# A change to a kernel

A Trainium2 kernel in raw Bass. Each change is traced through the code before it is run; then its result is given, and at the end why.

## The inputs

From the reference program:

~~~python
kernel_name = 'mk_gnn_resnorm_d4_gnn_r8_4a4dd9'
~~~

The reference program's inputs, by name, type and shape:

~~~text
x: float32 [6250, 128]
src: int32 [106250]
dst: int32 [106250]
edge_attr_64: float32 [106250, 64]
node_vec: float32 [6250]
L0_gnn_Wrel1: float32 [512, 128]
L0_gnn_brel1: float32 [512]
L0_gnn_Wroot1: float32 [512, 128]
L0_gnn_g1: float32 [512]
L0_gnn_b1: float32 [512]
L0_gnn_Wrel2: float32 [512, 512]
L0_gnn_brel2: float32 [512]
L0_gnn_Wroot2: float32 [512, 512]
L0_gnn_g2: float32 [512]
L0_gnn_b2: float32 [512]
L0_gnn_Wcls: float32 [128, 512]
L0_gnn_bcls: float32 [128]
L1_gnn_W1: float32 [128, 128]
L1_gnn_b1: float32 [128]
L1_gnn_W2: float32 [128, 128]
L3_gnn_Wl: float32 [128, 128]
L3_gnn_bl: float32 [128]
L3_gnn_Wr: float32 [128, 128]
L3_gnn_br: float32 [128]
L3_gnn_We: float32 [64, 128]
L3_gnn_att: float32 [4, 32]
L3_gnn_bias_out: float32 [128]
L3_gnn_gn_weight: float32 [128]
L3_gnn_gn_bias: float32 [128]
L3_gnn_gn_mean_scale: float32 [128]
~~~

## The kernel

This version passes the check below. Parts that the changes do not touch are left out, as marked.

~~~python
import concourse.bass as bass
from concourse import mybir
from contextlib import ExitStack
F32 = mybir.dt.float32
BF16 = mybir.dt.bfloat16
I32 = mybir.dt.int32
ALU = mybir.AluOpType
ACT = mybir.ActivationFunctionType
AX = mybir.AxisListType
N = 6250
E = 106250
F = 128
# ... lines 13 to 18 left out
P = 128
NT = -(-N // P)
NTP = NT + NT % 2
# ... lines 22 to 45 left out
EPS = 1e-5
W = 2 * F + 1
def wait(eng, sem, value):
    if isinstance(value, int) and value <= 0:
        return
    eng.wait_ge(sem, value)
def turns(eng, body, n, last=0):
    body(0)
    with eng.Fori(1, n) as it:
        body(it)
class Memory:
    def __init__(self, nc, ctx):
        self.nc, self.ctx, self.sems = nc, ctx, []
# ... lines 59 to 63 left out
    def sb(self, name, shape, dt=F32):
        return self.ctx.enter_context(self.nc.sbuf_tensor(name, shape, dt))
    def bank(self, name):
        return self.ctx.enter_context(self.nc.psum_tensor(name, [P, 512], F32))
    def sem(self, name):
        self.sems.append(self.nc.alloc_semaphore(name))
        return self.sems[-1]
def bc_last(ap, n):
    return ap.unsqueeze(2).broadcast_to([ap.shape[0], ap.shape[1], n])
def bc_mid(ap, n):
    return ap.unsqueeze(1).broadcast_to([ap.shape[0], n, ap.shape[1]])
# ... lines 75 to 106 left out
        s_x = m.sem("s_x")
# ... lines 108 to 115 left out
        s_tr = m.sem("s_tr")
# ... lines 117 to 223 left out
                def link(ins):
                    step(ins)
                    v.wait_ge(s_v, done)
# ... lines 227 to 289 left out
def max_pass(nc, g, tag, table, acc, clear=False):
    with ExitStack() as ctx:
# ... lines 292 to 315 left out
        s_go = m.sem(f"s_go{tag}")
# ... lines 317 to 338 left out
        with nc.Block() as block:
# ... lines 340 to 358 left out
                def body(it):
                    for h in range(2):
                        if not isinstance(it, int):
                            s.wait_ge(s_run, it * NG - NG + 2 * h + 2)
                        rows = g.d0flat[bass.ds(it * (U * P) + h * (U * P // 2), U * P // 2)]
                        s.dma_start(reset[:, h, :], rows.partition_broadcast(P)).then_inc(s_rst[h], 16)
                    if clear:
                        s.dma_start(g.M[bass.ds(it * P, P), 0:NT * P], zero[:, :]).then_inc(s_clear, 16)
# ... lines 367 to 415 left out
            def _(t):
# ... lines 417 to 438 left out
                def positions(G, q):
                    t.load(regs, g.T[0:1, bass.ds(G * GS, GS)])
                    T = [t.snap(r, min_val=0, max_val=NT - 1) for r in regs]
# ... lines 442 to 447 left out
                def body(it):
                    for q in range(NG):
                        G = it * NG + q
                        positions(G, q)
                        for lag, stage in ((3, select), (1, transposed), (2, back)):
                            if not (isinstance(it, int) and q < lag):
                                stage(G - lag, (q - lag) % NG)
# ... lines 455 to 484 left out
                def add(G, q, k, T):
                    if k == 0:
                        wait(v, s_sel, G + 1)
                    wait(v, s_acc, G * GS + k)
                    to = acc[:, bass.ds(T[k] * P, P)]
                    v.tensor_tensor(to, to, sel[q % 2][:, k * P:(k + 1) * P], ALU.add).then_inc(s_acc, 1)
# ... lines 491 to 546 left out
                def body(it):
                    for q in range(NG):
                        step(it, q)
# ... lines 550 to 552 left out
class Events:
    def __init__(self, sem, names):
        self.sem, self.names = sem, names
    def value(self, it, name, j):
        return it * (2 * len(self.names)) + 2 * self.names.index(name) + j + 1
    def wait(self, eng, it, name, j):
        eng.wait_ge(self.sem, self.value(it, name, j))
class Chain:
    def __init__(self, eng, sem, it, per):
        self.eng, self.sem, self.base, self.per, self.n = eng, sem, it * per, per, 0
    def link(self, ins):
        self.n += 1
        ins.then_inc(self.sem, 1)
        self.eng.wait_ge(self.sem, self.base + self.n)
    def end(self):
        assert self.n == self.per, (self.n, self.per)
# ... lines 569 to 575 left out
    ready = ch.n
# ... lines 577 to 580 left out
def root_of_variance(block, ready, s, var, s_root):
    @block.scalar
    def _(e):
        e.wait_ge(s, ready)
        e.activation(var[:, :], var[:, :], ACT.Sqrt).then_inc(s_root, 1)
HALF_TILES = NTP // 2
HT = -(-ET // NTP)
# ... lines 588 to 590 left out
def layer0(nc, g, a, tag, first, second):
    with ExitStack() as ctx:
        m = Memory(nc, ctx)
        KD = DH // P
        sb = lambda name, shape: m.sb(name + tag, shape)
# ... lines 596 to 602 left out
        xs, xT = sb("xs", [P, 2, F]), sb("xT", [P, 2, P])
        low, finite = sb("low", [P, 2, P]), sb("finite", [P, 2, P])
# ... lines 605 to 611 left out
        st, mv = sb("st", [P, 3, 2, 6]), sb("mv", [P, 3, 2, 2])
        root = sb("root", [P, 3, 2])
        tr = [m.bank(f"tr{tag}{j}") for j in range(2)]
        big = [m.bank(f"big{tag}{j}") for j in range(2)]
        small = [m.bank(f"small{tag}{j}") for j in range(2)]
        s_w = m.sem("s_w" + tag)
        s_load = [m.sem(f"s_load{tag}{j}") for j in range(2)]
        s_store = [m.sem(f"s_store{tag}{j}") for j in range(2)]
        s_chain = m.sem("s_chain" + tag)
        s_go = m.sem("s_go" + tag)
# ... lines 622 to 633 left out
        LINKS = 2 * ((2 + 6) * first + 2 * second + (6 + 6 + 1) * second)
# ... lines 635 to 641 left out
        with nc.Block() as block:
            @block.sync
            def _(s):
                for to, of in loads:
                    s.dma_start(to, of).then_inc(s_w, 16)
                def body(it):
                    for j in range(2):
                        T = it * 2 + j
# ... lines 650 to 776 left out
                    def norm(j, i, x, root_of):
                        act.wait(v, it, root_of, j)
                        ch.link(v.reciprocal(mv[:, i, j, 1:2], root[:, i, j:j + 1]))
                        ch.link(v.tensor_scalar(x, x, mv[:, i, j, 0:1], mv[:, i, j, 1:2], ALU.subtract, ALU.mult))
# ... lines 781 to 831 left out
def first_layer(nc, g, a):
# ... lines 833 to 836 left out
    with ExitStack() as ctx:
# ... lines 838 to 841 left out
        rows, rest = m.sb("biasb", [3, 2 * DH + F]), m.sb("biasrestb", [3, 2, 2 * DH + F])
        part = m.sb("biaspartb", [3, 3, 2 * DH + F], BF16)
# ... lines 844 to 846 left out
        xs, xT = m.sb("xsb", [P, 2, F]), m.sb("xTb", [P, 2, P])
        low, agg = m.sb("lowb", [P, 2, P]), m.sb("aggb", [P, 2, P])
# ... lines 849 to 851 left out
        st, mv = m.sb("stb", [P, 3, 2, 6]), m.sb("mvb", [P, 3, 2, 2])
        root, off = m.sb("rootb", [P, 3, 2]), m.sb("offb", [P, 2, 2])
        keyb, equal = m.sb("keyb", [P, 2, (HT + 2) * P]), m.sb("equalb", [P, 4, WIN])
        cntf, move = m.sb("cntfb", [P, HT]), m.sb("moveb", [P, HT], I32)
        tr = [m.bank(f"trb{j}") for j in range(2)]
        big = [[m.bank(f"bigb{i}{j}") for j in range(2)] for i in range(2)]
        small = [m.bank(f"smallb{j}") for j in range(2)]
        s_w, s_go, s_row = m.sem("s_wb"), m.sem("s_gob"), m.sem("s_rowb")
# ... lines 860 to 870 left out
        s_chain = {n: m.sem(f"s_chain{n}b") for n in "xabcd"}
        LINKS = {"x": 1, "a": 6, "b": 6, "c": 8, "d": 2}
# ... lines 873 to 880 left out
        bias = [(rows[:, row1], a["L0_gnn_brel1"].partition_broadcast(3)),
                (rows[:, row2], a["L0_gnn_brel2"].partition_broadcast(3)),
                (rows[:, rowc], a["L0_gnn_bcls"].partition_broadcast(3))]
# ... lines 884 to 886 left out
        J = range(2)
# ... lines 888 to 898 left out
        with nc.Block() as block:
            @block.gpsimd
            def _(p):
                for b in range(PUT1):
                    p.wait_ge(s_cv, (b + 1) * 4)
                    p.sem_inc(s_go, 1)
                    put_edges(p, g, b)
            @block.sync
            def _(s):
                for to, of in bias:
                    s.dma_start(to, of).then_inc(s_row, 16)
                for to, of in loads:
                    s.dma_start(to, of).then_inc(s_w, 16)
                def body(it):
                    for i in range(2):
                        if not isinstance(it, int):
                            s.wait_ge(s_cnt, (it * 2 + i - 1) * HT)
                        s.dma_start(keyb[:, i, :], g.keyrow.rearrange("k e -> (k e)")[
                            bass.ds((it * 2 + i) * (HT * P), (HT + 2) * P)].partition_broadcast(P)).then_inc(s_kb[i], 16)
                turns(s, body, HALF_TILES)
# ... lines 919 to 1038 left out
            def _(v):
# ... lines 1040 to 1057 left out
                def body(x, a, b, c, d):
# ... lines 1059 to 1115 left out
                    if d is not None:
                        for j in J:
                            pe_d.wait(v, d, "x12", j)
                            to = g.yflat[:, bass.ds((d * 2 + j) * F, F)]
# ... lines 1120 to 1156 left out
            def _(v):
                v.memset(half[:, :, :], 0.5).then_inc(s_half, 1)
            @block.sync
            def _(s):
                s.wait_ge(s_half, 1)
                for q in range(DH // F):
                    s.dma_start(g.hq[q][:, F:2 * F].rearrange("(t p) f -> p t f", p=P), half[:, :, :]).then_inc(s_out, 16)
                    s.dma_start(g.hq[q][0:N, 2 * F:2 * F + 1], a["node_vec"].unsqueeze(1)).then_inc(s_out, 16)
                s.wait_ge(s_out, 32 * (DH // F))
# ... lines 1166 to 1170 left out
            def _(s):
                s.dma_start(g.agg2[q, :, :], g.accT).then_inc(s_k, 16)
                s.wait_ge(s_k, 16)
def all_have_equal(nc, g):
    CH = 512
    chunks = [(lo, min(CH, N - lo)) for lo in range(0, N, CH)]
    with ExitStack() as ctx:
        m = Memory(nc, ctx)
        high = m.sb("high", [P, N])
# ... lines 1180 to 1201 left out
            def _(t):
                for c, (lo, n) in enumerate(chunks):
                    t.wait_ge(s_v, max(1, c))
                    t.matmul(shown[c % 2][:, 0:n], g.ones[:, :], high[:, lo:lo + n], start=True, stop=True
                             ).then_inc(s_t, 1)
def sum_pass(nc, g, tag, table, acc):
    with ExitStack() as ctx:
# ... lines 1209 to 1213 left out
        s_idx, s_go = m.sem(f"s_idx{tag}"), m.sem(f"s_go{tag}")
# ... lines 1215 to 1218 left out
        with nc.Block() as block:
# ... lines 1220 to 1251 left out
            def _(v):
# ... lines 1253 to 1259 left out
                def add(G, q):
                    v.load(regs, g.T[0:1, bass.ds(G * GS, GS)])
                    T = [v.snap(r, min_val=0, max_val=NT - 1) for r in regs]
                    wait(v, s_sel, G + 1)
                    for k in range(GS):
                        wait(v, s_acc, G * GS + k)
                        to = acc[:, bass.ds(T[k] * FN, FN)]
# ... lines 1267 to 1282 left out
def finish1(nc, g, tag):
    with ExitStack() as ctx:
        m = Memory(nc, ctx)
        mean, var = m.sb("mean1" + tag, [P, NTP]), m.sb("var1" + tag, [P, NTP])
        acc = g.acc[:, :].rearrange("p (t f) -> p t f", f=FN)
        s, s_root = m.sem("s_fin1" + tag), m.sem("s_root1" + tag)
        ready = []
        with nc.Block() as block:
            @block.vector
            def _(v):
                ch = Chain(v, s, 0, 0)
                ch.link(v.tensor_copy(g.deg[:, :], acc[:, :, F]))
                ch.link(v.tensor_tensor(g.y[:, :, :], g.y[:, :, :], bc_last(g.deg[:, :], F), ALU.mult))
                ch.link(v.tensor_tensor(g.xflat, g.xflat, g.yflat, ALU.add))
                ch.link(v.tensor_tensor(g.x[:, :, :], g.x[:, :, :], acc[:, :, 0:F], ALU.add))
                ready.append(nodes_layernorm(v, ch, g.x[:, :, :], g.y[:, :, :], mean[:, :], var[:, :], s_root))
            root_of_variance(block, ready[0], s, var, s_root)
CHAINS = 8
def scatter_pass(nc, g):
    HP = U * P // 2
    with ExitStack() as ctx:
# ... lines 1304 to 1312 left out
        before = m.sb("before2", [P, GS])
# ... lines 1314 to 1331 left out
        s_add = [m.sem(f"s_add2{i}") for i in range(CHAINS)]
        s_go = m.sem("s_go2")
        LK = 4
        with nc.Block() as block:
            @block.gpsimd
            def _(p):
# ... lines 1338 to 1340 left out
                p.affine_select(out=lower[:, :], in_=lower[:, :], compare_op=ALU.is_gt, fill=0.0,
                                base=0, pattern=[[-1, P]], channel_multiplier=1).then_inc(s_ini, 1)
# ... lines 1343 to 1362 left out
            def _(s):
# ... lines 1364 to 1366 left out
                def body(it):
                    for h in range(2):
                        if not isinstance(it, int):
                            s.wait_ge(s_same, it * NG - NG + 2 * h + 2)
                        at = bass.ds(it * (U * P) + h * HP, HP)
                        s.dma_start(dstb[:, h, :], g.drelflat[at].partition_broadcast(P)).then_inc(s_b[h], 16)
                        s.dma_start(srcb[:, h, :], g.srcflat[at].partition_broadcast(P)).then_inc(s_b[h], 16)
# ... lines 1374 to 1380 left out
                def body(it):
                    for q in range(NG):
                        G = it * NG + q
                        wait(s, s_v, G + 1)
                        wait(s, s_s, G - 1)
                        s.activation(val[:, q % 2, :], vps[q % 2][:, :], ACT.Copy).then_inc(s_vc, 1)
                        if not (isinstance(it, int) and q < 1):
                            sums(G - 1, (q - 1) % NG)
# ... lines 1389 to 1391 left out
            def _(t):
# ... lines 1393 to 1401 left out
                def body(it):
                    for q in range(NG):
                        G = it * NG + q
                        t.load(regs, g.T[0:1, bass.ds(G * GS, GS)])
                        T = [t.snap(r, min_val=0, max_val=NT - 1) for r in regs]
# ... lines 1407 to 1457 left out
        part = [m.sb(f"part{i}", [P, NTP, F]) for i in range(2)]
# ... lines 1459 to 1461 left out
            def _(y):
                for c in range(CHAINS):
                    wait(y, s, c - 1)
                    y.dma_start(part[c % 2][:, :, :], g.sums[c][0:NP, :].rearrange("(t p) f -> p t f", p=P)
                                ).then_inc(s_ld[c % 2], 16)
            @block.vector
            def _(v):
                ch = Chain(v, s, 0, 0)
                for c in range(CHAINS):
                    v.wait_ge(s_ld[c % 2], 16 * (c // 2 + 1))
                    ch.link(v.tensor_tensor(g.x[:, :, :], g.x[:, :, :], part[c % 2][:, :, :], ALU.add))
def dense_tables(nc, g, a):
    with ExitStack() as ctx:
# ... lines 1475 to 1485 left out
        high = m.sb("high_t", [P, KB, P])
        key = m.sb("key_t", [P, KB, P])
        edge = m.sb("edge_t", [P, 2, P])
        first, after = m.sb("first_t", [P, KB]), m.sb("after_t", [P, KB])
# ... lines 1490 to 1492 left out
        tr = [m.bank(f"trt{i}") for i in range(2)]
        badp = m.bank("badp")
        s_ini, s_ld = m.sem("s_init_t"), m.sem("s_ldt")
        s_v, s_tr, s_cp = m.sem("s_vt"), m.sem("s_trt"), m.sem("s_cpt")
        s_bad, s_out = m.sem("s_badt"), m.sem("s_outt")
        full = ET // P * P
        with nc.Block() as block:
            @block.gpsimd
            def _(p):
# ... lines 1502 to 1510 left out
                p.affine_select(out=g.earlier[:, :], in_=g.earlier[:, :], compare_op=ALU.is_gt, fill=1.0,
                                base=P // 2, pattern=[[-1, 2 * P]], channel_multiplier=1).then_inc(s_ini, 1)
# ... lines 1513 to 1539 left out
            def _(t):
                t.wait_ge(s_v, 18)
                i = 0
                for b in range(KB):
                    for of in (key, src_f, dst_f):
                        wait(t, s_cp, i - 1)
                        t.transpose(tr[i % 2][:, 0:P], of[:, b, :], g.ident[:, :]).then_inc(s_tr, 1)
                        i += 1
                t.matmul(badp[:, 0:1], g.ones[:, :], bad[:, :], start=True, stop=True).then_inc(s_bad, 1)
# ... lines 1549 to 1593 left out
def dense_sum(nc, g):
    WC = 2
    CH = NT // WC
    PAIRS = CH // 2
    assert NT == WC * CH + 1 and CH == 2 * PAIRS
    BANKS = 2 * WC
    with ExitStack() as ctx:
# ... lines 1601 to 1603 left out
        part = 7
        rest = m.sb("rests", [P, 2, part, F])
        mat = m.sb("mats", [P, 2, NT, WC * P], BF16)
        tmp, z = m.sb("tmp_ds", [P, BANKS, F]), m.sb("z_ds", [P, BANKS, F])
        st, mv = m.sb("st_ds", [P, BANKS, 6]), m.sb("mv_ds", [P, BANKS, 2])
        root = m.sb("root_ds", [P, BANKS])
        ps = [m.bank(f"pss{i}") for i in range(BANKS)]
        s_ld = [m.sem(f"s_lds{i}") for i in range(2)]
        s_x, s_pe, s_add = m.sem("s_x_ds"), m.sem("s_pe_ds"), m.sem("s_add_ds")
        s_var, s_root, s_chain = m.sem("s_var_ds"), m.sem("s_root_ds"), m.sem("s_chain_ds")
        s_go = m.sem("s_go_ds")
        SPLIT = 4 * NT // part + 2
        with nc.Block() as block:
            @block.gpsimd
            def _(p):
                for b in range(PUT1, PUTS):
                    put_edges(p, g, b)
            @block.sync
            def _(s):
                for c in range(CH + 1):
                    w = min(WC, NT - c * WC)
                    wait(s, s_pe, (c - 1) * WC)
                    need = [s.value_load(g.need[0:1, c, i:i + 1], min_val=16 * PUT, max_val=16 * PUT * (PUTS // 2))
                            for i in range(2)]
                    for i in range(2):
                        s.wait_ge(g.s_put[i], need[i])
                        s.sem_inc(s_go, 1)
# ... lines 1631 to 1633 left out
            def _(t):
                def tile(S, b, k):
                    wait(t, s_add, S - BANKS + 1)
                    for T in range(NT):
                        if isinstance(S, int) and S == 0 and T % part == 0:
                            t.wait_ge(s_x, 2 + 4 * (T // part + 1))
# ... lines 1640 to 1642 left out
                def body(it):
                    for b in range(2):
                        t.wait_ge(s_ld[b], 16 * (it + 1))
                        for k in range(WC):
                            tile((it * 2 + b) * WC + k, b, k)
                turns(t, body, PAIRS)
                t.wait_ge(s_ld[0], 16 * (PAIRS + 1))
                tile(CH * WC, 0, 0)
            @block.scalar
            def _(e):
                def one(S, i):
                    e.wait_ge(s_var, S + 1)
                    e.activation(root[:, i:i + 1], mv[:, i, 1:2], ACT.Sqrt).then_inc(s_root, 1)
                def body(it):
                    for i in range(BANKS):
                        one(it * BANKS + i, i)
                turns(e, body, PAIRS)
                one(PAIRS * BANKS, 0)
            @block.vector
            def _(v):
                n = 0
                def link(ins):
                    nonlocal n
                    ins.then_inc(s_x, 1)
                    n += 1
                link(v.memset(x3[:, :, 3 * F:3 * F + 1], 1.0))
                link(v.memset(g.deg[:, NT:NTP], 0.0))
                for c in range(NT // part):
                    at = slice(c * part, (c + 1) * part)
                    r = rest[:, c % 2, :, :]
                    hi, mid, lo = (x3[:, at, i * F:(i + 1) * F] for i in range(3))
                    link(v.tensor_copy(hi, x2[:, at, :]))
                    v.wait_ge(s_x, n)
                    link(v.tensor_tensor(r, x2[:, at, :], hi, ALU.subtract))
                    v.wait_ge(s_x, n)
                    link(v.tensor_copy(mid, r))
                    v.wait_ge(s_x, n)
                    link(v.tensor_tensor(lo, r, mid, ALU.subtract))
                v.wait_ge(s_x, n)
                assert n == SPLIT
                LINKS = 8
                def add(ch, S, i):
                    to, of = g.xflat[:, bass.ds(S * F, F)], g.yflat[:, bass.ds(S * F, F)]
                    v.wait_ge(s_pe, S + 1)
                    v.tensor_copy(g.deg[:, bass.ds(S, 1)], ps[i][:, 3 * F:3 * F + 1]).then_inc(s_chain, 1)
                    ch.n += 1
                    ch.link(v.tensor_tensor(tmp[:, i, :], to, ps[i][:, 0:F], ALU.add))
                    ch.link(v.tensor_tensor(tmp[:, i, :], tmp[:, i, :], ps[i][:, F:2 * F], ALU.add))
                    v.tensor_tensor(tmp[:, i, :], tmp[:, i, :], ps[i][:, 2 * F:3 * F], ALU.add).then_inc(s_add, 1)
                    v.wait_ge(s_add, S + 1)
                    ch.link(v.scalar_tensor_tensor(out=z[:, i, :], in0=of, scalar=g.deg[:, bass.ds(S, 1)], in1=tmp[:, i, :],
                                                   op0=ALU.mult, op1=ALU.add))
                    ch.link(v.bn_stats(st[:, i, :], z[:, i, :]))
                    v.sem_inc(s_go, 1)
                    ch.link(v.bn_aggr(mv[:, i, :], st[:, i, :]))
                    v.tensor_scalar(mv[:, i, 1:2], mv[:, i, 1:2], EPS, None, ALU.add).then_inc(s_var, 1)
                def norm(ch, S, i):
                    to = g.xflat[:, bass.ds(S * F, F)]
                    v.wait_ge(s_root, S + 1)
                    ch.link(v.reciprocal(mv[:, i, 1:2], root[:, i:i + 1]))
                    ch.link(v.tensor_scalar(to, z[:, i, :], mv[:, i, 0:1], mv[:, i, 1:2], ALU.subtract, ALU.mult))
                def body(it):
                    ch = Chain(v, s_chain, it, BANKS * LINKS)
                    if isinstance(it, int):
                        ch.base, ch.n = -2, 2
                    else:
                        ch.base = it * (BANKS * LINKS) - 2
                    for i in range(BANKS):
                        S = it * BANKS + i
                        if i or not isinstance(it, int):
                            norm(ch, S - 1, (i - 1) % BANKS)
                        add(ch, S, i)
                turns(v, body, PAIRS)
                ch = Chain(v, s_chain, 0, 0)
                ch.base = PAIRS * BANKS * LINKS - 2
                norm(ch, CH * WC - 1, BANKS - 1)
                add(ch, CH * WC, 0)
                norm(ch, CH * WC, 0)
def dense_pass(nc, g):
    WC = 4
    CH = NT // WC
    PAIRS = CH // 2
    assert NT == WC * CH + 1 and CH == 2 * PAIRS
    with ExitStack() as ctx:
        m = Memory(nc, ctx)
        x3 = m.sb("x3d", [P, NT, 3, F], BF16)
        part = 7
        rest = m.sb("restd", [P, 2, part, F])
# ... lines 1731 to 1737 stand in the diff
                def load(c, b, w):
                    s.dma_start(mat[:, b, :, 0:w * P],
                                g.M[0:NT * P, bass.ds(c * (WC * P), w * P)].rearrange("(t p) s -> p t s", p=P)
                                ).then_inc(s_ld[b], 16)
                def body(it):
                    for b in range(2):
                        wait(s, s_pe, (it * 2 + b - 1) * WC)
                        load(it * 2 + b, b, WC)
                load(0, 0, WC)
                load(1, 1, WC)
                with s.Fori(1, PAIRS) as it:
                    for b in range(2):
                        s.wait_ge(s_pe, (it * 2 + b - 1) * WC)
                        load(it * 2 + b, b, WC)
                s.wait_ge(s_pe, (CH - 1) * WC)
                load(CH, 0, 1)
            @block.tensor
            def _(t):
                t.wait_ge(s_x, 4 * NT // part)
                def tile(S, b, k):
                    wait(t, s_add, S - 3)
                    for T in range(NT):
                        ins = t.matmul(ps[k][:, 0:3 * F], mat[:, b, T, k * P:(k + 1) * P],
                                       x3[:, T, :, :].rearrange("p i f -> p (i f)"), start=T == 0, stop=T == NT - 1)
                    ins.then_inc(s_pe, 1)
                def body(it):
                    for b in range(2):
                        t.wait_ge(s_ld[b], 16 * (it + 1))
                        for k in range(WC):
                            tile((it * 2 + b) * WC + k, b, k)
                turns(t, body, PAIRS)
                t.wait_ge(s_ld[0], 16 * (PAIRS + 1))
                tile(CH * WC, 0, 0)
            @block.vector
            def _(v):
                n = 0
                def link(ins):
                    nonlocal n
                    ins.then_inc(s_x, 1)
                    n += 1
                for c in range(NT // part):
                    at = slice(c * part, (c + 1) * part)
                    r = rest[:, c % 2, :, :]
                    link(v.tensor_copy(x3[:, at, 0, :], g.x[:, at, :]))
                    v.wait_ge(s_x, n)
                    link(v.tensor_tensor(r, g.x[:, at, :], x3[:, at, 0, :], ALU.subtract))
                    v.wait_ge(s_x, n)
                    link(v.tensor_copy(x3[:, at, 1, :], r))
                    v.wait_ge(s_x, n)
# ... lines 1787 to 1900 stand in the diff
        m = Memory(nc, ctx)
        ring = m.sb("ring3", [P, NG, GS, F])
        idx = m.sb("idx3", [P, U3], I32)
        dstb = m.sb("dstb3", [P, 2, HP])
        eaT = m.sb("eaT3", [DE, NG, GS, P])
        apartT = m.sb("apartT3", [P, GS * P])
        hotT = m.sb("hotT3", [P, 2, GS * P], BF16)
        z = m.sb("z3", [P, 2, GS * F])
        leaky = m.sb("leaky3", [P, 2, GS * F])
        weighted = m.sb("weighted3", [P, 2, GS * F])
        nodes = m.sb("minus_p3", [P, 1])
        zps = [m.bank(f"zps3{i}") for i in range(2)]
# ... lines 1913 to 1922 left out
        s_w = m.sem("s_wt3")
        s_sc = m.sem("s_sc3")
        s_go = m.sem("s_go3")
# ... lines 1926 to 1928 left out
        with nc.Block() as block:
            @block.gpsimd
            def _(p):
                def body(it):
                    for q in range(NG3):
                        G, c = it * NG3 + q, q % NG
                        if q % NG == 0:
                            p.wait_ge(s_idx, it * 2 + q // NG + 1)
                            p.sem_inc(s_go, 1)
                        if not (isinstance(it, int) and q < NG):
                            p.wait_ge(s_zd, G - NG + 1)
                            p.sem_inc(s_go, 1)
                            p.wait_ge(s_rows[c], 16 * slot(it, q))
                            p.sem_inc(s_go, 1)
# ... lines 1943 to 1976 left out
            def _(s):
                s.wait_ge(s_ini, 1)
                def body(it):
                    for q in range(NG3):
# ... lines 1981 to 1989 left out
                        s.activation(hotT[:, c, :], apartT[:, :], ACT.Relu, scale=-1.0, bias=1.0).then_inc(s_hotT, 1)
                turns(s, body, TURNS3)
            @block.tensor
            def _(t):
                regs = [t.alloc_register(f"v3{j}") for j in range(GS)]
                def body(it):
                    for q in range(NG3):
                        G, c, b = it * NG3 + q, q % NG, q % 2
                        t.load(regs, g.T[0:1, bass.ds(G * GS, GS)])
                        T = [t.snap(r, min_val=0, max_val=NT - 1) for r in regs]
# ... lines 2000 to 2011 left out
            def _(v):
# ... lines 2013 to 2017 left out
                def heads(it, q):
                    G = it * NG3 + q
                    wait(v, s_w, G + 1)
                    to = g.score[:, :].rearrange("p (c h j) -> p c h j", h=HEADS, j=BLK)[:, GS * q:GS * (q + 1), :, bass.ds(it, 1)]
# ... lines 2022 to 2024 left out
                def step(it, q, new=True):
# ... lines 2026 to 2038 left out
                    if new:
                        wait(v, s_zd, G + 1)
                        wait(v, s_w, G - 1)
                        v.scalar_tensor_tensor(out=leaky[:, b, :], in0=z[:, b, :], scalar=0.2, in1=z[:, b, :],
                                               op0=ALU.mult, op1=ALU.max).then_inc(s_lk, 1)
                    if new:
                        wait(v, s_lk, G + 1)
                        wait(v, s_sc, G - 1)
                        v.tensor_tensor(weighted[:, b, :].rearrange("p (k f) -> p k f", k=GS),
                                        leaky[:, b, :].rearrange("p (k f) -> p k f", k=GS), bc_mid(g.att[:, :], GS),
                                        ALU.mult).then_inc(s_w, 1)
                def body(it):
                    for q in range(NG3):
                        step(it, q)
                turns(v, body, TURNS3)
                step(TURNS3, 0, False)
def segment_weights(nc, g):
    with ExitStack() as ctx:
# ... lines 2057 to 2059 left out
        S = m.sb("S6", [HJ, LEN])
# ... lines 2061 to 2134 left out
            def _(s):
                for h in range(HEADS):
                    s.dma_start(reset[h * BLK:(h + 1) * BLK, 0:LEN],
                                g.d0row[0:SPX, :].rearrange("(j c) e -> j (c e)", c=U3)).then_inc(s_rst, 16)
# ... lines 2139 to 2177 left out
def weighted_pass(nc, g, a):
    with ExitStack() as ctx:
# ... lines 2180 to 2195 left out
        with nc.Block() as block:
# ... lines 2197 to 2253 left out
            def _(v):
# ... lines 2255 to 2257 left out
                def add(G, q):
                    v.load(regs, g.T[0:1, bass.ds(G * GS, GS)])
                    T = [v.snap(r, min_val=0, max_val=NT - 1) for r in regs]
                    wait(v, s_o, G + 1)
                    for k in range(GS):
                        wait(v, s_out, G * GS + k)
                        to = g.out[:, bass.ds(T[k] * FX, FX)]
                        v.tensor_tensor(to, to, ops[q % 2][k // 2][:, (k % 2) * FX:(k % 2 + 1) * FX], ALU.add
                                        ).then_inc(s_out, 1)
                def body(it):
                    for q in range(NG3):
                        G, c = it * NG3 + q, q % NG
                        wait(v, s_o, G - NG + 1)
                        v.tensor_tensor(hot[:, c, :, :], bc_mid(g.iota_n[:, :], GS),
                                        bc_last(g.drel[:, bass.ds(G * GS, GS)], P), ALU.is_equal).then_inc(s_hot, 1)
                        if not (isinstance(it, int) and q < 2):
                            add(G - 2, (q - 2) % NG)
# ... lines 2275 to 2277 left out
def node_tail(nc, g, a):
    GT = 4
    groups = [(lo, min(GT, NTP - lo)) for lo in range(0, NTP, GT)]
    n = len(groups)
    assert NT % GT == 1 and NTP == NT + 1
    with ExitStack() as ctx:
# ... lines 2284 to 2288 left out
        part = m.sb("partn", [P, 2, GT * F])
# ... lines 2290 to 2292 left out
        neg, var, root = m.sb("negn", [P, NTP]), m.sb("varn", [P, NTP]), m.sb("rootn", [P, NTP])
        tr = [m.bank(f"trl{j}") for j in range(2)]
        zp = [m.bank(f"zl{j}") for j in range(2)]
        mp, vp = m.bank("mpn"), m.bank("vpn")
        s_es, s_tr, s_lT, s_zp = m.sem("s_esn"), m.sem("s_trn"), m.sem("s_lTn"), m.sem("s_zpn")
# ... lines 2298 to 2301 left out
        s_xr, s_neg, s_var, s_ve, s_root = m.sem("s_xrn"), m.sem("s_negn"), m.sem("s_varn"), m.sem("s_ven"), m.sem("s_rootn")
        s_rec, s_fin, s_st, s_go = m.sem("s_recn"), m.sem("s_finn"), m.sem("s_stn"), m.sem("s_gon")
# ... lines 2304 to 2311 left out
        with nc.Block() as block:
            @block.vector
            def _(v):
# ... lines 2315 to 2400 left out
                def normal(i):
# ... lines 2402 to 2405 left out
                    for k in range(w):
                        T = lo + k
# ... lines 2408 to 2415 left out
            def _(t):
                def product(i):
                    lo, w = groups[i]
                    t.wait_ge(s_lT, i + 1)
                    wait(t, s_z, i - 1)
                    for k in range(w):
                        ins = t.matmul(zp[i % 2][:, k * F:(k + 1) * F], lT[:, i % 2, k * P:(k + 1) * P], g.We[:, :],
                                       start=True, stop=True)
                    ins.then_inc(s_zp, 1)
# ... lines 2425 to 2444 left out
            def _(e):
# ... lines 2446 to 2462 left out
                for i, (lo, w) in enumerate(groups):
                    e.wait_ge(s_neg, i + 1)
                    for k in range(w):
                        T = lo + k
                        ins = e.activation(part[:, i % 2, k * F:(k + 1) * F], flat(g.xflat, T, 1), ACT.Square,
                                           bias=neg[:, T:T + 1], accum_out=var[:, T:T + 1])
                    ins.then_inc(s_var, 1)
# ... lines 2470 to 2473 left out
            def _(p):
                def sums(i):
                    lo, w = groups[i]
                    p.tensor_tensor(flat(g.xr, lo, w), flat(g.xr, lo, w), flat(g.xl, lo, w), ALU.add).then_inc(s_x0, 1)
# ... lines 2478 to 2480 left out
                for i, (lo, w) in enumerate(groups):
                    p.wait_ge(s_lk, i + 1)
                    at = lk[:, i % 2, 0:w * F].rearrange("p (t f) -> p t f", f=F)
                    p.tensor_tensor(at, at, bc_mid(g.att[:, :], w), ALU.mult).then_inc(s_at, 1)
# ... lines 2485 to 2491 left out
                for i, (lo, w) in enumerate(groups):
                    p.wait_ge(s_sc, i + 1)
                    rows = flat(zf, lo, w).rearrange("p (t f) -> p t f", f=F)
                    p.tensor_tensor(rows, rows, bc_mid(g.vec["gn_bias"][:, :], w), ALU.add).then_inc(s_gb, 1)
            @block.sync
            def _(s):
                for i, (lo, w) in enumerate(groups):
                    s.wait_ge(s_fin, i + 1)
                    if lo + w <= NT - 1:
                        s.dma_start(out[lo * P:(lo + w) * P, :].rearrange("(t p) f -> p t f", p=P),
                                    g.x[:, lo:lo + w, :]).then_inc(s_st, 16)
                    else:
                        s.dma_start(out[(NT - 1) * P:N, :], g.x[0:N - (NT - 1) * P, NT - 1, :]).then_inc(s_st, 16)
                s.wait_ge(s_st, 16 * n)
def layer3(nc, g, a):
    with ExitStack() as ctx:
        m = Memory(nc, ctx)
        g.We, g.att = m.sb("We", [DE, F]), m.sb("att", [P, F])
        s_w = m.sem("s_we")
        with nc.Block() as block:
            @block.sync
            def _(s):
                s.dma_start(g.We[:, :], a["L3_gnn_We"][:, :]).then_inc(s_w, 16)
                s.dma_start(g.att[:, :], a["L3_gnn_att"].rearrange("h c -> (h c)").partition_broadcast(P)).then_inc(s_w, 16)
                s.wait_ge(s_w, 32)
# ... lines 2517 to 2523 left out
                    g.xr3 = Memory(nc, cr).sb("xr3", [P, NTP * 3 * F], BF16)
# ... lines 2525 to 2535 left out
def build(nc, a):
# ... lines 2537 to 2555 left out
    g.xl_rows = dram("xl_rows", (NP, F))
    g.xr_rows = dram("xr_rows", (NP, F))
    g.rows = dram("xl_of_steps", (SPX, P, F))
    with ExitStack() as ctx:
        ctx.enter_context(nc.allow_non_contiguous_dma(reason="columns of positions and node tiles, a few thousand words"))
# ... lines 2561 to 2570 left out
        g.ident = m.sb("ident", [P, P])
        g.lack = m.sb("lack_i", [P, 1], I32)
        g.deg = m.sb("deg", [P, NTP])
        g.x = m.sb("x_nodes", [P, NTP, F])
        g.xflat = g.x[:, :, :].rearrange("p t f -> p (t f)")
        with ExitStack() as c12:
            m12 = Memory(nc, c12)
            g.acc = m12.sb("acc", [P, NTP * FN])
            g.accT = g.acc[:, 0:NP]
            g.y = m12.sb("y_nodes", [P, NTP, F])
            g.yflat = g.y[:, :, :].rearrange("p t f -> p (t f)")
            g.place = m12.sb("places", [P, KB * P], I32)
            g.cnt, g.need = m12.sb("edge_cnt", [P, HT * NTP], BF16), m12.sb("puts_needed", [P, (NT + 1) // 2, 2], I32)
            g.s_put = [m12.sem(f"s_put{i}") for i in range(2)]
            with ExitStack() as c0:
                m0 = Memory(nc, c0)
# ... lines 2587 to 2599 left out
                    layer0(nc, g, a, "f", True, False)
                    general_tables(nc, g, a)
                    for q in range(DH // F):
                        max_pass(nc, g, f"q{q}", g.hq[q][0:N, :], g.accT)
                        keep_agg2(nc, g, q)
                    layer0(nc, g, a, "s", False, True)
                    sum_pass(nc, g, "1g", g.x2[0:N, :], g.acc[:, :])
                    finish1(nc, g, "g")
                    scatter_pass(nc, g)
                    add_sums(nc, g)
                with nc.Else():
                    nc.all_engine_barrier()
                    first_layer(nc, g, a)
# ... lines 2613 to 2619 stand in the diff
    import concourse.bacc as bacc
    from concourse.bass_utils import run_bass_kernel_spmd as run
    nc = bacc.Bacc("TRN2", target_bir_lowering=False, num_devices=1)
    arrays, aps = {}, {}
    transposed = {"L0_gnn_Wrel1": "Wrel1T", "L0_gnn_Wroot1": "Wroot1T", "L0_gnn_Wrel2": "Wrel2T",
                  "L0_gnn_Wroot2": "Wroot2T", "L0_gnn_Wcls": "WclsT", "L1_gnn_W1": "W1T", "L1_gnn_W2": "W2T"}
    for name, v in inputs.items():
        v = np.asarray(v)
        if name in transposed:
            v, name = v.T, transposed[name]
        if name == "edge_attr_64":
            rows = np.zeros((ET * P, DE), v.dtype)
# ... lines 2632 to 2645 left out
~~~

## The check

Each version is built for the chip and then run in the instruction-level simulator with its race detector on. The run must end, and the outputs must be finite and agree with the reference within bounds. A version can fail by a data race, a semaphore race, a deadlock, NaN or inf, wrong values, a read of memory that it has not written, or a refusal by the build. The simulator fills memory that was never written with NaN and refuses most reads of bytes that still belong to an earlier tile.

## Change 1, to the kernel above

~~~diff
--- before.py
+++ after.py
@@ -1731,7 +1731,9 @@
         mat = m.sb("matd", [P, 2, NT, WC * P], BF16)
         ps = [m.bank(f"psd{i}") for i in range(4)]
         s_x, s_ld, s_pe, s_add = m.sem("s_xd"), [m.sem(f"s_ldd{i}") for i in range(2)], m.sem("s_ped"), m.sem("s_addd")
-        tmp = m.sb("tmpd", [P, 4, F])
+        tmp, z = m.sb("tmpd", [P, WC, F]), m.sb("zd", [P, WC, F])
+        st, mv, root = m.sb("std", [P, WC, 6]), m.sb("mvd", [P, WC, 2]), m.sb("rootd", [P, WC])
+        s_var, s_root, s_chain, s_go = m.sem("s_vard"), m.sem("s_rootd"), m.sem("s_chaind"), m.sem("s_god")
         with nc.Block() as block:
             @block.sync
             def _(s):
@@ -1787,114 +1789,158 @@
                     link(v.tensor_tensor(x3[:, at, 2, :], r, x3[:, at, 1, :], ALU.subtract))
                 v.wait_ge(s_x, n)
                 assert n == 4 * NT // part
-                def add(S, k):
-                    to = g.xflat[:, bass.ds(S * F, F)]
+                LINKS = 6
+                def add(ch, S, i):
                     v.wait_ge(s_pe, S + 1)
-                    v.tensor_tensor(tmp[:, k, :], to, ps[k][:, 0:F], ALU.add).then_inc(s_x, 1)
-                    v.wait_ge(s_x, S * 2 + 4 * NT // part + 1)
-                    v.tensor_tensor(tmp[:, k, :], tmp[:, k, :], ps[k][:, F:2 * F], ALU.add).then_inc(s_x, 1)
-                    v.wait_ge(s_x, S * 2 + 4 * NT // part + 2)
-                    v.tensor_tensor(to, tmp[:, k, :], ps[k][:, 2 * F:3 * F], ALU.add).then_inc(s_add, 1)
-                def body(it):
+                    ch.link(v.tensor_tensor(tmp[:, i, :], g.xflat[:, bass.ds(S * F, F)], ps[i][:, 0:F], ALU.add))
+                    ch.link(v.tensor_tensor(tmp[:, i, :], tmp[:, i, :], ps[i][:, F:2 * F], ALU.add))
+                    v.tensor_tensor(z[:, i, :], tmp[:, i, :], ps[i][:, 2 * F:3 * F], ALU.add).then_inc(s_add, 1)
+                    v.wait_ge(s_add, S + 1)
+                    v.sem_inc(s_go, 1)
+                    ch.link(v.bn_stats(st[:, i, :], z[:, i, :]))
+                    v.sem_inc(s_go, 1)
+                    ch.link(v.bn_aggr(mv[:, i, :], st[:, i, :]))
+                    v.tensor_scalar(mv[:, i, 1:2], mv[:, i, 1:2], EPS, None, ALU.add).then_inc(s_var, 1)
+                def norm(ch, S, i):
+                    v.wait_ge(s_root, S + 1)
+                    ch.link(v.reciprocal(mv[:, i, 1:2], root[:, i:i + 1]))
+                    ch.link(v.tensor_scalar(g.xflat[:, bass.ds(S * F, F)], z[:, i, :], mv[:, i, 0:1], mv[:, i, 1:2],
+                                            ALU.subtract, ALU.mult))
+                def body(it):
+                    ch = Chain(v, s_chain, it, 2 * WC * LINKS)
+                    if isinstance(it, int):
+                        ch.base, ch.n = -2, 2
+                    else:
+                        ch.base = it * (2 * WC * LINKS) - 2
                     for i in range(2 * WC):
-                        add(it * (2 * WC) + i, i % WC)
+                        S = it * (2 * WC) + i
+                        if i or not isinstance(it, int):
+                            norm(ch, S - 1, (i - 1) % WC)
+                        add(ch, S, i % WC)
                 turns(v, body, PAIRS)
-                add(CH * WC, 0)
-def finish2(nc, g):
-    with ExitStack() as ctx:
-        m = Memory(nc, ctx)
-        mean, var = m.sb("mean2", [P, NTP]), m.sb("var2", [P, NTP])
-        tmp = m.sb("tmp2", [P, NTP, F])
-        ready, s_root, s_fin = [], m.sem("s_root2"), m.sem("s_fin2")
-        with nc.Block() as block:
-            @block.vector
-            def _(v):
-                ch = Chain(v, s_fin, 0, 0)
-                ready.append(nodes_layernorm(v, ch, g.x[:, :, :], tmp[:, :, :], mean[:, :], var[:, :], s_root))
-            root_of_variance(block, ready[0], s_fin, var, s_root)
+                ch = Chain(v, s_chain, 0, 0)
+                ch.base = PAIRS * 2 * WC * LINKS - 2
+                norm(ch, CH * WC - 1, WC - 1)
+                add(ch, CH * WC, 0)
+                norm(ch, CH * WC, 0)
+            @block.scalar
+            def _(e):
+                def one(S, i):
+                    e.wait_ge(s_var, S + 1)
+                    e.activation(root[:, i:i + 1], mv[:, i, 1:2], ACT.Sqrt).then_inc(s_root, 1)
+                def body(it):
+                    for i in range(2 * WC):
+                        one(it * (2 * WC) + i, i % WC)
+                turns(e, body, PAIRS)
+                one(CH * WC, 0)
 def layer3_nodes(nc, g, a):
+    GT = 4
+    groups = [(lo, min(GT, NTP - lo)) for lo in range(0, NTP, GT)]
+    n = len(groups)
     with ExitStack() as ctx:
         m = Memory(nc, ctx)
         wlr = m.sb("wlr", [P, 2, F])
         bias = m.sb("bias_lr", [P, 2, F])
-        xs, xT = m.sb("xs3", [P, 2, F]), m.sb("xT3", [P, 2, P])
-        xl = m.sb("xl3", [P, 2, F])
-        xr, rest = m.sb("xr3w", [P, 2, F]), m.sb("rest3", [P, 2, F])
+        xT = m.sb("xT3", [P, 2, GT * P])
+        xl, xr = m.sb("xl3", [P, 2, GT, F]), m.sb("xr3w", [P, 4, GT, F])
+        rest = m.sb("rest3", [P, 4, GT, F])
         tr = [m.bank(f"tr3{j}") for j in range(2)]
-        lr = [m.bank(f"lr3{j}") for j in range(2)]
-        s_w = m.sem("s_w3")
-        s_store = [m.sem(f"s_store3{j}") for j in range(2)]
-        pe = Events(m.sem("s_pe3"), ["xT", "lr"])
-        act = Events(m.sem("s_act3"), ["xs", "xT"])
-        dve = Events(m.sem("s_dve3"), ["xl", "xr", "hi", "rest", "mid", "lo"])
+        lr = [ctx.enter_context(nc.psum_tensor(f"lr3{j}", [P, 2, 512], F32)) for j in range(2)]
+        s_w, s_tr, s_xT, s_lr = m.sem("s_w3"), m.sem("s_tr3"), m.sem("s_xT3"), m.sem("s_lr3")
+        s_xl, s_xr, s_hi, s_rest = m.sem("s_xl3"), m.sem("s_xr3"), m.sem("s_hi3"), m.sem("s_rest3")
+        s_mid, s_lo, s_stl, s_str = m.sem("s_mid3"), m.sem("s_lo3"), m.sem("s_stl3"), m.sem("s_str3")
+        piece = g.xr3[:, :].rearrange("p (t i f) -> p t i f", i=3, f=F)
         with nc.Block() as block:
             @block.sync
             def _(s):
                 for c, (w, b) in enumerate((("L3_gnn_Wl", "L3_gnn_bl"), ("L3_gnn_Wr", "L3_gnn_br"))):
                     s.dma_start(wlr[:, c, :], a[w][:, :]).then_inc(s_w, 16)
                     s.dma_start(bias[:, c, :], a[b].partition_broadcast(P)).then_inc(s_w, 16)
-                def body(it):
-                    for j in range(2):
-                        dve.wait(s, it, "xl", j)
-                        s.dma_start(g.xl_rows[bass.ds((it * 2 + j) * P, P), :], xl[:, j, :]).then_inc(s_store[j], 16)
-                    for j in range(2):
-                        dve.wait(s, it, "xr", j)
-                        s.dma_start(g.xr_rows[bass.ds((it * 2 + j) * P, P), :], xr[:, j, :]).then_inc(s_store[j], 16)
-                turns(s, body, HALF_TILES)
-                for j in range(2):
-                    s.wait_ge(s_store[j], 32 * HALF_TILES)
-            @block.scalar
-            def _(s):
-                def body(it):
-                    for j in range(2):
-                        if not isinstance(it, int):
-                            pe.wait(s, it - 1, "xT", j)
-                        s.activation(xs[:, j, :], g.xflat[:, bass.ds((it * 2 + j) * F, F)], ACT.Copy).then_inc(act.sem, 1)
-                    for j in range(2):
-                        pe.wait(s, it, "xT", j)
-                        s.activation(xT[:, j, :], tr[j][:, 0:P], ACT.Copy).then_inc(act.sem, 1)
-                turns(s, body, HALF_TILES)
+                for i, (lo, w) in enumerate(groups):
+                    at = slice(lo * P, (lo + w) * P)
+                    s.wait_ge(s_xl, i + 1)
+                    s.dma_start(g.xl_rows[at, :].rearrange("(t p) f -> p t f", p=P), xl[:, i % 2, 0:w, :]).then_inc(s_stl, 16)
+                    s.wait_ge(s_xr, i + 1)
+                    s.dma_start(g.xr_rows[at, :].rearrange("(t p) f -> p t f", p=P), xr[:, i % 4, 0:w, :]).then_inc(s_str, 16)
+                s.wait_ge(s_stl, 16 * n)
+                s.wait_ge(s_str, 16 * n)
             @block.tensor
             def _(t):
-                t.wait_ge(s_w, 64)
-                def body(it):
-                    for j in range(2):
-                        act.wait(t, it, "xs", j)
-                        t.transpose(tr[j][:, 0:P], xs[:, j, :], g.ident[:, :]).then_inc(pe.sem, 1)
-                    for j in range(2):
-                        act.wait(t, it, "xT", j)
-                        if not isinstance(it, int):
-                            dve.wait(t, it - 1, "xr", j)
-                        t.matmul(lr[j][:, 0:2 * F], xT[:, j, :], wlr[:, :, :].rearrange("p c f -> p (c f)"),
-                                 start=True, stop=True).then_inc(pe.sem, 1)
-                turns(t, body, HALF_TILES)
+                def product(i):
+                    lo, w = groups[i]
+                    t.wait_ge(s_xT, i + 1)
+                    wait(t, s_xr, i - 1)
+                    for k in range(w):
+                        ins = t.matmul(lr[i % 2][:, k // 2, k % 2 * 2 * F:(k % 2 + 1) * 2 * F], xT[:, i % 2, k * P:(k + 1) * P],
+                                       wlr[:, :, :].rearrange("p c f -> p (c f)"), start=True, stop=True)
+                    ins.then_inc(s_lr, 1)
+                for i, (lo, w) in enumerate(groups):
+                    wait(t, s_xT, i - 1)
+                    for k in range(w):
+                        ins = t.transpose(tr[i % 2][:, k * P:(k + 1) * P], g.x[:, lo + k, :], g.ident[:, :])
+                    ins.then_inc(s_tr, 1)
+                    if i == 1:
+                        t.wait_ge(s_w, 64)
+                    if i:
+                        product(i - 1)
+                product(n - 1)
+            @block.scalar
+            def _(e):
+                def high(i):
+                    lo, w = groups[i]
+                    e.wait_ge(s_xr, i + 1)
+                    e.activation(piece[:, lo:lo + w, 0, :], xr[:, i % 4, 0:w, :], ACT.Copy).then_inc(s_hi, 1)
+                def middle(i):
+                    lo, w = groups[i]
+                    e.wait_ge(s_rest, i + 1)
+                    e.activation(piece[:, lo:lo + w, 1, :], rest[:, i % 4, 0:w, :], ACT.Copy).then_inc(s_mid, 1)
+                for i in range(n + 3):
+                    if i < n:
+                        e.wait_ge(s_tr, i + 1)
+                        wait(e, s_lr, i - 1)
+                        w = groups[i][1]
+                        e.activation(xT[:, i % 2, 0:w * P], tr[i % 2][:, 0:w * P], ACT.Copy).then_inc(s_xT, 1)
+                    if 0 <= i - 2 < n:
+                        high(i - 2)
+                    if 0 <= i - 3 < n:
+                        middle(i - 3)
             @block.vector
             def _(v):
                 v.wait_ge(s_w, 64)
-                def part(it, j, i):
-                    return g.xr3[:, bass.ds((it * 2 + j) * 3 * F + i * F, F)]
-                def body(it):
-                    J = range(2)
-                    for j in J:
-                        pe.wait(v, it, "lr", j)
-                        if not isinstance(it, int):
-                            v.wait_ge(s_store[j], it * 32)
-                        v.tensor_tensor(xl[:, j, :], lr[j][:, 0:F], bias[:, 0, :], ALU.add).then_inc(dve.sem, 1)
-                    for j in J:
-                        v.tensor_tensor(xr[:, j, :], lr[j][:, F:2 * F], bias[:, 1, :], ALU.add).then_inc(dve.sem, 1)
-                    for j in J:
-                        dve.wait(v, it, "xr", j)
-                        v.tensor_copy(part(it, j, 0), xr[:, j, :]).then_inc(dve.sem, 1)
-                    for j in J:
-                        dve.wait(v, it, "hi", j)
-                        v.tensor_tensor(rest[:, j, :], xr[:, j, :], part(it, j, 0), ALU.subtract).then_inc(dve.sem, 1)
-                    for j in J:
-                        dve.wait(v, it, "rest", j)
-                        v.tensor_copy(part(it, j, 1), rest[:, j, :]).then_inc(dve.sem, 1)
-                    for j in J:
-                        dve.wait(v, it, "mid", j)
-                        v.tensor_tensor(part(it, j, 2), rest[:, j, :], part(it, j, 1), ALU.subtract).then_inc(dve.sem, 1)
-                turns(v, body, HALF_TILES)
+                def both(i):
+                    lo, w = groups[i]
+                    v.wait_ge(s_lr, i + 1)
+                    wait(v, s_stl, 16 * (i - 1))
+                    wait(v, s_str, 16 * (i - 3))
+                    wait(v, s_rest, i - 3)
+                    wait(v, s_hi, i - 3)
+                    for c, (to, sem) in enumerate(((xl[:, i % 2, 0:w, :], s_xl), (xr[:, i % 4, 0:w, :], s_xr))):
+                        if w == GT:
+                            of = lr[i % 2][:, :, :].rearrange("p o (k c f) -> p (o k) c f", c=2, f=F)[:, :, c, :]
+                        else:
+                            of = lr[i % 2][:, 0, :].rearrange("p (k c f) -> p k c f", c=2, f=F)[:, :, c, :]
+                        v.tensor_tensor(to, of, bc_mid(bias[:, c, :], w), ALU.add).then_inc(sem, 1)
+                def remainder(i):
+                    lo, w = groups[i]
+                    v.wait_ge(s_hi, i + 1)
+                    v.wait_ge(s_xr, i + 1)
+                    wait(v, s_lo, i - 3)
+                    wait(v, s_mid, i - 3)
+                    v.tensor_tensor(rest[:, i % 4, 0:w, :], xr[:, i % 4, 0:w, :], piece[:, lo:lo + w, 0, :], ALU.subtract
+                                    ).then_inc(s_rest, 1)
+                def low(i):
+                    lo, w = groups[i]
+                    v.wait_ge(s_mid, i + 1)
+                    v.wait_ge(s_rest, i + 1)
+                    v.tensor_tensor(piece[:, lo:lo + w, 2, :], rest[:, i % 4, 0:w, :], piece[:, lo:lo + w, 1, :], ALU.subtract
+                                    ).then_inc(s_lo, 1)
+                for i in range(n + 3):
+                    if i < n:
+                        both(i)
+                    if 0 <= i - 1 < n:
+                        remainder(i - 1)
+                    if 0 <= i - 3 < n:
+                        low(i - 3)
 def score_pass(nc, g, a):
     HP = 2 * GS * P
     with ExitStack() as ctx:
@@ -2613,7 +2659,6 @@
                     c0.close()
                     dense_sum(nc, g)
         dense_pass(nc, g)
-        finish2(nc, g)
         layer3(nc, g, a)
 def kernel(**inputs):
     import numpy as np
~~~

### Trace

**Step 1. Inventory, in diff order.**
- dense_pass allocation: `tmp` keeps its bytes as [P, WC, F]. New: `z`, `st`, `mv`, `root`, and semaphores `s_var`, `s_root`, `s_chain`, `s_go`.
- dense_pass vector: `add` now writes `z`, then statistics. New `norm` writes `g.xflat`. A chain of 6 links per tile. `s_x` is no longer raised per tile.
- dense_pass scalar: a new square root block on `mv` and `root`.
- finish2 is removed, with its call.
- layer3_nodes: rewritten over static groups of 4 tiles. `xs` is gone. `xT`, `xl` have 2 slots, `xr`, `rest` 4 slots. `lr` is two tensors of two banks. One semaphore per event, and DMA semaphores `s_stl` and `s_str`.

**Step 2. Sizes.** NT = ceil(6250/128) = 49 and NTP = 50. In dense_pass WC = 4, CH = 12, PAIRS = 6. The new buffers add 2048 + 96 + 32 + 16 bytes, beside 100352 (`mat`), 37632 (`x3`), 7168, 2048 and 25600 (`g.x`), so space is not close. In layer3_nodes PSUM takes 2 banks for `tr` and 4 for `lr`, 6 of 8. Its SBUF tensors total about 26 KiB against about 7 before, beside 38400 bytes for `g.xr3`.

**Step 3. Chain counts in dense_pass.** `add` links four times: two adds, `bn_stats`, `bn_aggr`. `norm` links twice. That is LINKS = 6. Trip 0: base -2, n = 2, so the first link waits for 1. It makes 8 adds and 7 norms, 32 + 14 = 46. Trip 1 has base 48 - 2 = 46, first wait 47. After trip 5 the total is 46 + 5*48 = 286, and the tail base is 6*48 - 2 = 286. The counts agree.

**Step 4. Hazards in dense_pass.** Can `root[i]` be overwritten by S+4 before norm(S) reads it? The scalar write waits for `s_var` at S+5. That increment follows norm(S), whose links the vector engine awaited. Can `mv` be read before EPS lands? The scalar engine waits for `s_var` S+1, and `norm` waits for `s_root` S+1. `z` is complete at `v.wait_ge(s_add, S + 1)` before `bn_stats`. PE refills `ps[k]` at `wait(t, s_add, S - 3)`, after add(S-4). `x3` was cut from `g.x` for all tiles before, at `v.wait_ge(s_x, n)`, so the in-place norm does not disturb a later product. The 28 `s_x` increments still meet the PE's wait for 28. `s_go` has no waiter here.

**Step 5. What finish2 did.** It normalised all 50 tiles; now tiles 0 to 48 are done, S = 48 last. Tile 49 stays raw. finish2 read it already, so it was written before; its rows lie beyond N = 6250 and node_tail stores none of them. The body of nodes_layernorm is left out; the printed dense_sum uses the same bn_stats form for the previous layer. Nothing printed needs tile 49 normalised.

**Step 6. Groups and PE in layer3_nodes.** groups has n = 13, the last (48, 2). transpose(i) waits for `s_xT` i-1, so copy i-2 has left `tr[i % 2]`. Four transposes in one bank are harmless because nothing accumulates. Product k writes bank k//2 at column (k%2)*256, inside one bank, each with `start=True`. Copy `xT`(i) waits for `s_lr` i-1, so product i-2 is done.

product(i) waits only for `s_xr` i-1 though the `xl` add reads `lr` too. That add precedes the `xr` add on VectorE, whose queue is strict FIFO by the Trainium skill's PSUM page. The wait count therefore covers group i-2 as far as that ordering goes. The skill's pages do not say how a detector counts it, so this remains a minor doubt.

**Step 7. Views.** For w = 4, `(o k)` merges strides 512 and 256 with k = 2, a regular stride of 256. For w = 2 bank 0 alone holds both tiles. The vector add has one PSUM input. Bf16 outputs go to SBUF. These operands are legal.

**Step 8. Deadlock?** Vector trip j runs both(j), remainder(j-1), low(j-3). remainder(j-1) needs high(j-1), which is on scalar trip j+1 after the `xT`(j+1) copy. That needs transpose(j+1) and product(j-1). product(j-1) needs only both(j-3). middle(j-3) on scalar trip j needs remainder(j-3), done at vector trip j-2. The tail: high(12) on scalar trip 14 serves remainder(12) on vector trip 13, and middle(12) on trip 15 serves low(12) on 15. For the last group no engine waits on itself. No cycle.

**Step 9. Slot reuse by compute.** `xr[i % 4]` is rewritten after `s_rest` i-3 and `s_hi` i-3, so remainder(i-4) and high(i-4) are done. `rest[i % 4]` is rewritten after `s_lo` i-3 and `s_mid` i-3. Both cover the readers on compute engines.

**Step 10. Slot reuse by the stores.** The sync block issues, per group, `.then_inc(s_stl, 16)` from `xl[:, i % 2, ...]` and `.then_inc(s_str, 16)` from `xr[:, i % 4, ...]`. It waits only for `s_xl` and `s_xr` between groups; store completion is awaited only at the end, 16*13 each. The vector engine reuses slots after `wait(v, s_stl, 16 * (i - 1))` and `wait(v, s_str, 16 * (i - 3))`.

Take i = 2. The wait is `s_stl` ≥ 16, meant as "store 0 has read slot 0". Is store 1 held back until store 0 finishes? Store 1 is issued at `s_xl` ≥ 2, after both(1), whose wait was `wait(v, s_stl, 0)`, skipped. So stores 0 and 1 can both be in flight on one semaphore, up to 32. Sixteen can come from parts of each.

The Trainium skill's DMA page says each participating engine posts its own +1, that completion is not FIFO per issuing engine, and that two DMAs in flight sharing a semaphore can satisfy a wait before the earlier one is whole. The common sync queue thus closes nothing.

**Step 11. Does another wait repair it?** For i = 2, `s_str` and the others are skipped or concern compute. A middle trip, i = 6: the wait is 80, needing stores 0 to 4, while store 5 may be issued after both(5), which only awaited 64. The same ambiguity. `s_str` at i = 4 waits for 16 while stores 0 to 3 may be in flight, up to 64. The replaced code used `s_store[j]` per slot and waited for `it * 32`, everything issued on that semaphore so far, so it had no such ambiguity. The total waits at the end are unambiguous.

**Step 12. Weighing.** dense_pass closes by its counts. layer3_nodes has no deadlock and legal operands. Its intermediate waits on `s_stl`, first at group 2, and on `s_str`, first at group 4, can be met by increments of different DMAs. The ambiguity does not depend on data. The resulting overwrite of `xl` under a store would be a consequence of the same fault; the wait itself is met first. The forecast is a semaphore race on `s_stl`. The remaining chance of passing is that the checker treats one queue's completions as ordered.

Verdict before the run: it fails with a semaphore race (chance of passing: 15 in 100).

### Result

The version failed with a semaphore race.

~~~text
SemaphoreRace: DVE (I-20515) waits for semaphore $111 s_stl3 >= 16, which can be met by SP (I-20219) (incremented it to 16) and also by SP (I-20223) (incremented it to 32): on hardware the wait may pass after either.
~~~

## Trying a fix

Step 10 found this fault: the DVE wait `s_stl3 >= 16` is group 2's, and the message's two SP increments, to 16 and to 32, are those of stores 0 and 1. Step 11 names the same slip on `s_str`. Each slot needs its own semaphore, waited to everything issued on it.

~~~diff
--- before.py
+++ after.py
@@ -1849,5 +1849,7 @@
         s_w, s_tr, s_xT, s_lr = m.sem("s_w3"), m.sem("s_tr3"), m.sem("s_xT3"), m.sem("s_lr3")
         s_xl, s_xr, s_hi, s_rest = m.sem("s_xl3"), m.sem("s_xr3"), m.sem("s_hi3"), m.sem("s_rest3")
-        s_mid, s_lo, s_stl, s_str = m.sem("s_mid3"), m.sem("s_lo3"), m.sem("s_stl3"), m.sem("s_str3")
+        s_mid, s_lo = m.sem("s_mid3"), m.sem("s_lo3")
+        s_stl = [m.sem(f"s_stl3{j}") for j in range(2)]
+        s_str = [m.sem(f"s_str3{j}") for j in range(4)]
         piece = g.xr3[:, :].rearrange("p (t i f) -> p t i f", i=3, f=F)
         with nc.Block() as block:
@@ -1860,9 +1862,11 @@
                     at = slice(lo * P, (lo + w) * P)
                     s.wait_ge(s_xl, i + 1)
-                    s.dma_start(g.xl_rows[at, :].rearrange("(t p) f -> p t f", p=P), xl[:, i % 2, 0:w, :]).then_inc(s_stl, 16)
+                    s.dma_start(g.xl_rows[at, :].rearrange("(t p) f -> p t f", p=P), xl[:, i % 2, 0:w, :]).then_inc(s_stl[i % 2], 16)
                     s.wait_ge(s_xr, i + 1)
-                    s.dma_start(g.xr_rows[at, :].rearrange("(t p) f -> p t f", p=P), xr[:, i % 4, 0:w, :]).then_inc(s_str, 16)
-                s.wait_ge(s_stl, 16 * n)
-                s.wait_ge(s_str, 16 * n)
+                    s.dma_start(g.xr_rows[at, :].rearrange("(t p) f -> p t f", p=P), xr[:, i % 4, 0:w, :]).then_inc(s_str[i % 4], 16)
+                for j in range(2):
+                    s.wait_ge(s_stl[j], 16 * len(range(j, n, 2)))
+                for j in range(4):
+                    s.wait_ge(s_str[j], 16 * len(range(j, n, 4)))
             @block.tensor
             def _(t):
@@ -1911,6 +1915,6 @@
                     lo, w = groups[i]
                     v.wait_ge(s_lr, i + 1)
-                    wait(v, s_stl, 16 * (i - 1))
-                    wait(v, s_str, 16 * (i - 3))
+                    wait(v, s_stl[i % 2], 16 * (i // 2))
+                    wait(v, s_str[i % 4], 16 * (i // 4))
                     wait(v, s_rest, i - 3)
                     wait(v, s_hi, i - 3)
~~~

Before `both(i)` a slot has had i // 2 or i // 4 stores, all of them awaited, and store i is issued only after that wait, so no uncounted increment can meet it. With 13 groups the final counts are 7 and 6 stores, then 4, 3, 3 and 3. Four more semaphores should fit. The main doubt is a fault that the stop hid, such as `product` waiting on `s_xr` alone; VectorE's order likely covers that. Chance of passing: 84 in 100.

The patched version passed the check.

The pass confirms the patch as a whole, which was not run on a chip. It cures the fault: each slot's wait counts all stores issued on its semaphore. The `s_str` lines were not run alone, and no message named that semaphore. The grouping and the slot counts stay, so no overlap that the change had soundly is given up; the cost is four more semaphores. No other printed place needs the same mend.

## Why change 1 failed

The deciding rule is on the Trainium skill's DMA page: a store's 16 increments come from engines that finish independently, so two stores in flight on one semaphore can fill a count before the earlier one has landed. An uncounted increment is safe when it is ordered after the wait, or after the increments that the wait counted; here it was neither. Before the change, `s_store[j]` protected these lines: `it * 32` was everything issued on it so far. On a chip the add could overwrite `xl` while store 0 still reads it; the page supports that, but it was not run on a chip.

The trace in hindsight. The forecast was right, and step 10 decided it. Step 8 is false where it says "product(j-1) needs only both(j-3)": product(i) also runs `t.wait_ge(s_xT, i + 1)`, so it needs the copy of group j-1 too; that copy is earlier and no cycle arises. Its words "For the last group no engine waits on itself" are also false as written: `remainder` and `low` run `v.wait_ge(s_xr, i + 1)` and `v.wait_ge(s_rest, i + 1)` on counts that VectorE itself raises, but it raises them earlier in its own order, so nothing hangs. Step 5 rested on the left-out body of nodes_layernorm. The second ambiguity, on `s_str`, is removed in the patched version. Step 6's doubt about `lr` being covered through `s_xr`, and step 5's raw tile 49, stand unchanged in the patched version, which passed, so the check accepts both.

To carry over. When a change puts several DMAs on one semaphore, as here one for a rotating buffer in place of one per slot, check at each intermediate wait whether a later DMA on that semaphore can already be in flight. The wait is sound if its value equals all that can have been issued on that semaphore by then, or if each uncounted DMA is ordered after the wait or after the completion of the DMAs it counts.
